# Converting the last two experts' w2 weights during attention, with key tiles repacked and route-stage w2 loads made smaller

A Trainium2 kernel in raw Bass, reviewed for correctness before it was run.

## The reference

~~~python
import numpy as np
import jax
import jax.numpy as jnp
def _softmax(x, axis=-1):
    return jax.nn.softmax(x, axis=axis)
def _gelu(x):
    return jax.nn.gelu(x, approximate=True)
def _silu(x):
    return jax.nn.silu(x)
def _sigmoid(x):
    return jax.nn.sigmoid(x)
def _layernorm(x, axis=-1, eps=1e-05):
    m = jnp.mean(x, axis=axis, keepdims=True)
    v = jnp.var(x, axis=axis, keepdims=True)
    return (x - m) / jnp.sqrt(v + eps)
def _scatter_add(tgt, idx, src, axis=0):
    return tgt.at[idx].add(src)
def _segment_sum(src, seg, n):
    return jax.ops.segment_sum(src, seg, n)
kernel_name = 'mk_adaln_d1_jaxref_r4_66eb12'
def setup_inputs(seed: int=0):
    np.random.seed(seed)
    _w = jnp.asarray
    def _L0_attn_setup():
        import jax, jax.numpy as jnp
        import numpy as np
        D_MODEL = 256
        N_HEADS = 16
        TOP_FACTOR = 5
        key = jax.random.key(seed)
        ks = jax.random.split(key, 9)
        B, L, D = (2, 1024, D_MODEL)
        s = 0.02
        return {'x': jax.random.normal(ks[0], (B, L, D), dtype=jnp.float32), 'Wq': jax.random.normal(ks[1], (D, D), dtype=jnp.float32) * s, 'bq': jnp.zeros((D,), dtype=jnp.float32), 'Wk': jax.random.normal(ks[2], (D, D), dtype=jnp.float32) * s, 'bk': jnp.zeros((D,), dtype=jnp.float32), 'Wv': jax.random.normal(ks[3], (D, D), dtype=jnp.float32) * s, 'bv': jnp.zeros((D,), dtype=jnp.float32), 'Wo': jax.random.normal(ks[4], (D, D), dtype=jnp.float32) * s, 'bo': jnp.zeros((D,), dtype=jnp.float32)}
    _L0_attn_in = _L0_attn_setup()
    def _L0_ffn_setup():
        import jax, jax.numpy as jnp
        import numpy as np
        H, F, E, TOPK = (256, 1024, 8, 2)
        B, S = (4, 256)
        key = jax.random.key(seed)
        ks = jax.random.split(key, 7)
        s_h = 1.0 / np.sqrt(H)
        s_f = 1.0 / np.sqrt(F)
        return {'x': jax.random.normal(ks[0], (B, S, H), dtype=jnp.float32), 'router_w': jax.random.uniform(ks[1], (H, E), jnp.float32, -s_h, s_h), 'router_b': jax.random.uniform(ks[2], (E,), jnp.float32, -s_h, s_h), 'w1': jax.random.uniform(ks[3], (E, H, F), jnp.float32, -s_h, s_h), 'b1': jax.random.uniform(ks[4], (E, F), jnp.float32, -s_h, s_h), 'w2': jax.random.uniform(ks[5], (E, F, H), jnp.float32, -s_f, s_f), 'b2': jax.random.uniform(ks[6], (E, H), jnp.float32, -s_f, s_f)}
    _L0_ffn_in = _L0_ffn_setup()
    _L0_c = _w((lambda *s: np.random.randn(*s).astype(np.float32) * 0.05)(2, 256))
    _L0_wmod = _w((lambda *s: np.random.randn(*s).astype(np.float32) * 0.05)(256, 6 * 256) * 256 ** (-0.5))
    _d = {'L0_attn_x': _L0_attn_in['x'], 'L0_attn_Wq': _L0_attn_in['Wq'], 'L0_attn_bq': _L0_attn_in['bq'], 'L0_attn_Wk': _L0_attn_in['Wk'], 'L0_attn_bk': _L0_attn_in['bk'], 'L0_attn_Wv': _L0_attn_in['Wv'], 'L0_attn_bv': _L0_attn_in['bv'], 'L0_attn_Wo': _L0_attn_in['Wo'], 'L0_attn_bo': _L0_attn_in['bo'], 'L0_ffn_router_w': _L0_ffn_in['router_w'], 'L0_ffn_router_b': _L0_ffn_in['router_b'], 'L0_ffn_w1': _L0_ffn_in['w1'], 'L0_ffn_b1': _L0_ffn_in['b1'], 'L0_ffn_w2': _L0_ffn_in['w2'], 'L0_ffn_b2': _L0_ffn_in['b2'], 'L0_c': _L0_c, 'L0_wmod': _L0_wmod}
    _x0 = _d['L0_attn_x']
    _d['L0_attn_x'] = jax.random.normal(jax.random.fold_in(jax.random.key(seed), 1), (2, 2048, 256), dtype=_x0.dtype)
    del _x0
    return _d
def reference(L0_attn_x, L0_attn_Wq, L0_attn_bq, L0_attn_Wk, L0_attn_bk, L0_attn_Wv, L0_attn_bv, L0_attn_Wo, L0_attn_bo, L0_ffn_router_w, L0_ffn_router_b, L0_ffn_w1, L0_ffn_b1, L0_ffn_w2, L0_ffn_b2, L0_c, L0_wmod):
    def _L0_attn_ref(x, Wq, bq, Wk, bk, Wv, bv, Wo, bo):
        import jax, jax.numpy as jnp
        import numpy as np
        D_MODEL = 256
        N_HEADS = 16
        TOP_FACTOR = 5
        B, L, D = x.shape
        H = N_HEADS
        hd = D // H
        BH = B * H
        top_u = max(1, L // TOP_FACTOR)
        def proj(W, b):
            y = x @ W.T + b
            return y.reshape(B, L, H, hd).transpose(0, 2, 1, 3).reshape(BH, L, hd)
        Q = proj(Wq, bq)
        K = proj(Wk, bk)
        V = proj(Wv, bv)
        query_norms = jnp.linalg.norm(Q, axis=2)
        _, top_idx = jax.lax.top_k(query_norms, top_u)
        Q_sel = jnp.take_along_axis(Q, top_idx[:, :, None], axis=1)
        scale = 1.0 / hd ** 0.5
        scores = jnp.einsum('bud,bld->bul', Q_sel, K) * scale
        attn = jax.nn.softmax(scores, axis=-1)
        out_sel = jnp.einsum('bul,bld->bud', attn, V)
        out_full = jnp.zeros((BH, L, hd), dtype=x.dtype)
        out_full = out_full.at[jnp.arange(BH)[:, None], top_idx].set(out_sel)
        out = out_full.reshape(B, H, L, hd).transpose(0, 2, 1, 3).reshape(B, L, D)
        return out @ Wo.T + bo
    def _L0_ffn_ref(x, router_w, router_b, w1, b1, w2, b2):
        import jax, jax.numpy as jnp
        import numpy as np
        H, F, E, TOPK = (256, 1024, 8, 2)
        B, S = (4, 256)
        bsz, seq, hid = x.shape
        xf = x.reshape(-1, hid)
        T = xf.shape[0]
        logits = xf @ router_w + router_b
        probs = jax.nn.softmax(logits, axis=-1)
        topk_w, topk_i = jax.lax.top_k(probs, TOPK)
        topk_w = topk_w / jnp.sum(topk_w, axis=-1, keepdims=True)
        gates = jnp.zeros((T, E), dtype=x.dtype)
        gates = gates.at[jnp.arange(T)[:, None], topk_i].set(topk_w)
        h = jax.nn.relu(jnp.einsum('th,ehf->tef', xf, w1) + b1)
        y = jnp.einsum('tef,efh->teh', h, w2) + b2
        out = jnp.einsum('te,teh->th', gates, y)
        return out.reshape(bsz, seq, hid)
    x = L0_attn_x
    mod = (_silu(L0_c) @ L0_wmod).reshape(L0_c.shape[0], 6, 1, -1)
    sa, ca, ga, sb, cb, gb = (mod[:, 0], mod[:, 1], mod[:, 2], mod[:, 3], mod[:, 4], mod[:, 5])
    ga = (2 * (ga >= 0) - 1) * jnp.maximum(jnp.abs(ga), 0.25)
    gb = (2 * (gb >= 0) - 1) * jnp.maximum(jnp.abs(gb), 0.25)
    h = _layernorm(x, axis=-1) * (1 + ca) + sa
    x = x + ga * _L0_attn_ref(h, L0_attn_Wq, L0_attn_bq, L0_attn_Wk, L0_attn_bk, L0_attn_Wv, L0_attn_bv, L0_attn_Wo, L0_attn_bo)
    h = _layernorm(x, axis=-1) * (1 + cb) + sb
    x = x + gb * _L0_ffn_ref(h, L0_ffn_router_w, L0_ffn_router_b, L0_ffn_w1, L0_ffn_b1, L0_ffn_w2, L0_ffn_b2)
    return x
_drawn_inputs = setup_inputs
def setup_inputs(seed=0):
    import zlib
    import numpy as np
    out = dict(_drawn_inputs(seed))
    spreads = {'L0_attn_bq': (0.0, 0.8),
     'L0_attn_bk': (0.0, 2.0),
     'L0_attn_bv': (0.0, 0.8),
     'L0_attn_bo': (0.0, 0.321)}
    factors = {'L0_attn_Wq': 8.0,
     'L0_attn_Wk': 8.0,
     'L0_attn_Wv': 8.0,
     'L0_attn_Wo': 8.0,
     'L0_ffn_router_b': 6.604,
     'L0_ffn_b1': 26.458,
     'L0_ffn_b2': 8.0}
    for name, (base, spread) in spreads.items():
        noise = np.random.default_rng([zlib.crc32(name.encode()), seed]).standard_normal(out[name].shape)
        drawn = base * np.exp(spread * noise) if base else spread * noise
        out[name] = jnp.asarray(drawn.astype(out[name].dtype))
    for name, factor in factors.items():
        out[name] = (out[name] * factor).astype(out[name].dtype)
    return out
~~~

## The kernel before

This version passed the check below.

Parts that the change does not touch are left out, as marked.

~~~python
import itertools
from contextlib import ExitStack
import concourse.bass as bass
from concourse import mybir
F32 = mybir.dt.float32
BF16 = mybir.dt.bfloat16
F16 = mybir.dt.float16
I32 = mybir.dt.int32
U32 = mybir.dt.uint32
ALU = mybir.AluOpType
ACT = mybir.ActivationFunctionType
AX = mybir.AxisListType.X
P = 128
B, L, D = 2, 2048, 256
H = 16
HD = D // H
N = B * H
TPB = L // P
NT = B * TPB
KD = D // P
TOP = L // 5
TOPE = TOP + TOP % 2
QT = -(-TOP // P)
QTAIL = TOP - (QT - 1) * P
SCALE = HD ** -0.5
EPS = 1e-5
SEG = 4
SEGL = L // SEG
TERMS = 6
PARTS = 3
HELD = 4
STACK_K = ((0, 3), (3, 2), (5, 1))
KR = TERMS * HD
SLOT_L, SLOT_C = 32, -(-TOP // 32)
GH, GN = 4, N // 4
E, F, TOPK = 8, 1024, 2
FB = F // P
MT = 256
SUB = MT // P
PAIRS_ALL = NT * P * TOPK
WHOLE = -(-(PAIRS_ALL - E * (MT - 1)) // MT)
UNITS = (PAIRS_ALL - WHOLE * MT + E * (P - 1)) // P
UNITS += UNITS % SUB
JOBS = WHOLE + UNITS
TILES = WHOLE + UNITS // SUB
COLS = TILES * SUB
SPLIT = UNITS // SUB
ROWS = B * L
HW = D + TOPK
WSCALE = 256.0
# ... lines 51 to 54 left out
def places(nc, own, block):
# ... lines 56 to 59 left out
    def sem(name):
        sems.append(nc.alloc_semaphore(f"{block}_{name}"))
        return sems[-1]
    own.callback(clear)
    return (lambda name, shape, dt: own.enter_context(nc.sbuf_tensor(f"{block}_{name}", shape, dt)),
            lambda name, shape, dt: own.enter_context(nc.psum_tensor(f"{block}_{name}", shape, dt)),
# ... lines 66 to 85 left out
WCH = 1024
PIECES = 4
# ... lines 88 to 106 left out
def setup_block(nc, ctx, io, cst):
    with ExitStack() as own:
# ... lines 109 to 132 left out
        with nc.Block() as block:
# ... lines 134 to 176 left out
            def _(pe):
                pe.wait_ge(const_done, 3)
                for i in range(3):
                    pe.wait_ge(w_here[i], 16)
                    for k in range(KD):
                        for m in range(KD):
# ... lines 183 to 228 left out
def project_block(nc, ctx, io, cst):
    with ExitStack() as own:
        sb, ps, sem = places(nc, own, "project")
        R, BLK = 4, 4
        NB = NT // BLK
# ... lines 234 to 264 left out
        def unrolled(stages):
            for step in range(NT + len(stages) - 1):
                for s, stage in enumerate(stages):
                    if stage is not None and 0 <= step - s < NT:
                        stage(step - s)
        def last_of_block(stage):
            return lambda t: stage(t // BLK) if t % BLK == BLK - 1 else None
        def save_parts(eng, j, oc):
# ... lines 273 to 276 left out
        with nc.Block() as block:
# ... lines 278 to 292 left out
            def _(dve):
# ... lines 294 to 305 left out
                def norm(t):
                    j, i = divmod(t, BLK)
                    wait(dve, h_ps, t - R + 1)
                    dve.wait_ge(rstd_done, j + 1)
                    dve.tensor_scalar(h[t % R][:, :], x[:, t, :], mv[j % 2][:, i, 0:1], rstd[j % 2][:, i:i + 1], ALU.subtract, ALU.mult).then_inc(h_done, 1)
                    if i == 1 and j + 1 < NB:
                        stats(j + 1)
# ... lines 313 to 325 left out
                FIX = 5
                def modulation(t):
# ... lines 328 to 330 left out
                    for at, j in ((FIX + 1, 0), (FIX + 5, 3)):
                        if t == at:
                            wait(dve, fixed, 1 if j else 0)
                            dve.tensor_scalar(sgn[:, :, :], row(j), 0.0, 2.0, ALU.is_ge, ALU.mult).then_inc(signs, 1)
                        if t == at + 1:
# ... lines 336 to 346 left out
                def last_keys():
# ... lines 348 to 353 left out
                    for oc in range(KD):
                        dve.wait_ge(last_y[oc], 1)
                        dve.wait_ge(last_first[oc], 1)
                        dve.tensor_tensor(krest[oc][:, :], yk[oc][:, :], k3[(NB - 1) % 2][oc][:, 0, :], ALU.subtract).then_inc(last_rest, 1)
                    for oc in range(KD):
                        dve.wait_ge(last_second, oc + 1)
                        dve.tensor_tensor(k3[(NB - 1) % 2][oc][:, 2, :], krest[oc][:, :], k3[(NB - 1) % 2][oc][:, 1, :], ALU.subtract).then_inc(last_third, 1)
                last_keys()
            @block.gpsimd
            def _(pool):
                def heads(a):
                    return a[:, :].rearrange("p (h d) -> p h d", h=H)
                def second(t):
                    pool.wait_ge(part0_done, t + 1)
                    wait(pool, part2_done, t - R + 1)
                    pool.tensor_tensor(heads(rest[t % R]), heads(y[t % R]), q3[t % 8][:, :, 1, :], ALU.subtract).then_inc(rest_done, 1)
                def third(t):
                    pool.wait_ge(part1_done, t + 1)
                    pool.tensor_tensor(q3[t % 8][:, :, 3, :], heads(rest[t % R]), q3[t % 8][:, :, 2, :], ALU.subtract).then_inc(part2_done, 1)
                def second_k(j):
                    for oc in range(KD if j < NB - 1 else 0):
                        pool.wait_ge(yk_done, KD * j + oc + 1)
                        pool.wait_ge(kpart0_done, KD * j + oc + 1)
                        wait(pool, kpart2_done, KD * (j - 1) + oc + 1)
                        pool.tensor_tensor(krest[oc][:, :], yk[oc][:, :], k3[j % 2][oc][:, 0, :], ALU.subtract).then_inc(krest_done, 1)
                def third_k(j):
                    for oc in range(KD if j < NB - 1 else 0):
                        pool.wait_ge(kpart1_done, KD * j + oc + 1)
                        pool.tensor_tensor(k3[j % 2][oc][:, 2, :], krest[oc][:, :], k3[j % 2][oc][:, 1, :], ALU.subtract).then_inc(kpart2_done, 1)
                unrolled([None, None, None, None, None, second, third, last_of_block(second_k), None, last_of_block(third_k)])
            @block.scalar
# ... lines 385 to 468 left out
def select_block(nc, ctx, io, cst):
    with ExitStack() as own:
# ... lines 471 to 476 left out
        BITS = 31
        PAIRS = BITS // 2
# ... lines 479 to 514 left out
        WR = 4
        wraw = [half2[:, 2 * (WR + i) * WCH:2 * (WR + i + 1) * WCH].bitcast(F32) for i in range(WR)]
        w_here, whi_done, scaled_done, wlo_done = [sem(f"w_here{i}") for i in range(WR)], sem("whi_done"), sem("scaled_done"), sem("wlo_done")
        WFIRST, WLAST = 0, E * PIECES // 2
        W, CLEARS = D, 8
        attn = io["attn_d"][0:B * L * H, :].rearrange("r d -> (r d)").rearrange("(c p a w) -> c p a w", c=CLEARS, p=P, w=W)
        with nc.Block() as block:
            @block.sync
            def _(sp):
# ... lines 524 to 530 left out
                for i in range(WFIRST, WLAST):
                    wait(sp, wlo_done, i - WFIRST - WR + 1)
                    sp.dma_start(raw_tile(wraw[i % WR], i), raw_of(io, i)).then_inc(w_here[i % WR], 16)
                sp.dma_start(cst["wo"], io["Wo"].rearrange("(m p) i -> p m i", p=P)).then_inc(const_here, 16)
                sp.dma_start(cst["bo"], io["bo"].rearrange("(a n) -> a n", a=1).broadcast_to([P, D])).then_inc(const_here, 16)
# ... lines 536 to 544 left out
            def _(pool):
# ... lines 546 to 564 left out
                for i in range(WFIRST, WLAST):
                    pool.wait_ge(scaled_done, i - WFIRST + 1)
                    pool.tensor_tensor(weight_part(cst, i, 1), raw_tile(wraw[i % WR], i), weight_part(cst, i, 0), ALU.subtract).then_inc(wlo_done, 1)
            @block.scalar
            def _(act):
                for i in range(WFIRST, WLAST):
                    act.wait_ge(w_here[i % WR], 16 * ((i - WFIRST) // WR + 1))
                    act.activation(weight_part(cst, i, 0), raw_tile(wraw[i % WR], i), ACT.Copy, scale=WSCALE).then_inc(whi_done, 1)
                    act.wait_ge(whi_done, i - WFIRST + 1)
                    act.activation(raw_tile(wraw[i % WR], i), raw_tile(wraw[i % WR], i), ACT.Copy, scale=WSCALE).then_inc(scaled_done, 1)
                act.wait_ge(lanes_ready, 1)
                for g in range(GN):
# ... lines 577 to 672 left out
                        step.n += 1
                    lanes = slice(h * SLOT_L, (h + 1) * SLOT_L)
                    dve.scalar_tensor_tensor(out=cst["tidx"][lanes, :], in0=p_id[lanes, :, SLOT_C - 1, h], scalar=float(H), in1=tailoff[lanes, :],
                                             op0=ALU.mult, op1=ALU.add).then_inc(v_step, 1)
                    step.n += 1
                dve.wait_ge(v_step, step.n)
def attend_block(nc, ctx, io, cst):
    with ExitStack() as own:
        sb, ps, sem = places(nc, own, "attend")
        CH = 512
        NK = L // CH
        FULL = QT - 1
        NA = FULL * NK + 1
        assert NK == 4 and NA == 13 and QTAIL <= 32
        U = 4
        GRP = 4
        VC = 32
        vh = [sb(f"vh{i}", [P, TPB, VC], F32) for i in range(U)]
        kt = [cst["w2"][:, E // 2 + i, 0:FB // 2, :, :].rearrange("p b a n -> p (b a n)").bitcast(BF16) for i in range(U)]
        qt = [sb(f"qt{i}", [P, TOPE], BF16) for i in range(U)]
        qsel = [sb(f"qsel{i}", [P, FULL, HELD * HD], BF16) for i in range(U)]
        qtail = sb("qtail", [P, HELD * HD], BF16)
        half1 = cst["w1"][:, E // 2:, :, :, :].rearrange("p e k a f -> p (e k a f)")
        half2 = cst["w2"][:, E // 2:, :, :, :].rearrange("p e b a n -> p (e b a n)")
        prob = half1[:, 0:2 * TPB * TOP].bitcast(F32).rearrange("p (t q) -> p t q", t=TPB)
        pvs = sb("pvs", [P, TOP], F32)
        mxh = sb("mxh", [P, QT, NK], F32)
        mneg = sb("mneg", [P, QT], F32)
        mpart = sb("mpart", [P, QT, 2], BF16)
        recip = sb("recip", [P, QT], F32)
        outs, otail = cst["outs"], cst["otail"]
        fold = sb("fold", [P, HD + 1], F32)
        idle, idled = [sb(f"idle{i}", [P, 512], F32) for i in range(2)], [sem(f"idled{i}") for i in range(2)]
        p_a = [ps(f"p_a{i}", [P, 512], F32) for i in range(3)]
        p_b = [ps(f"p_b{i}", [P, 512], F32) for i in range(3)]
        p_o = ps("p_o", [P, 512], F32)
        p_m = ps("p_m", [P, 512], F32)
        p_mb = p_m[:, :].bitcast(BF16)
        vh_done, q_ps, q_done, tail_here = sem("vh_done"), sem("q_ps"), sem("q_done"), sem("tail_here")
        k_here, q_here = [sem(f"k_here{i}") for i in range(U)], [sem(f"q_here{i}") for i in range(U)]
        a_ps, a_done, mrow_ps, mrow_done = sem("a_ps"), sem("a_done"), sem("mrow_ps"), sem("mrow_done")
        b_ps, prob_done, pv_ps, pvs_done, out_ps, out_done = sem("b_ps"), sem("prob_done"), sem("pv_ps"), sem("pvs_done"), sem("out_ps"), sem("out_done")
        scattered, tail_out = [sem("scattered0"), sem("scattered1")], sem("tail_out")
        fold_done, pads_done, mxh_done, g_step, v_step, read_done = sem("fold_done"), sem("pads_done"), sem("mxh_done"), sem("g_step"), sem("v_step"), sem("read_done")
        VSTEP = 4
        vn = cst["v"].rearrange("p i b (h d) -> p i (b h) d", h=H)
        def tile_bank(j):
            return p_a[0] if j == 0 else p_b[(j - 1) % 3]
        def chunk_bank(a):
            return p_a[a % 3] if a < 6 else p_a[(a + 1) % 3]
        q_bank = p_a[2]
        def steps(eng, run):
            for c in range(U):
                run(c, c)
            with eng.Fori(1, N // U - 1) as i:
                for c in range(U):
                    run(U * i + c, c)
            for c in range(U):
                run(N - U + c, c)
        def has(n):
            return not isinstance(n, int) or 0 <= n < N
        with nc.Block() as block:
            @block.sync
            def _(sp):
                def load_k(n, u):
                    wait(sp, b_ps, TPB * (n - U + 1))
                    rows = io["k3_d"][bass.ds(n, 1)].rearrange("a r d l -> (a r d) l")
                    for at, count in STACK_K:
                        sp.dma_start(kt[u][at * HD:(at + count) * HD, :], rows[0:count * HD, :]).then_inc(k_here[u], 16)
                steps(sp, load_k)
            @block.gpsimd
            def _(pool):
                def gather_chunk(n, c):
                    pool.indirect_dma_start(out=qsel[n % U][:, c, :], out_offset=None, in_=io["q3_d"],
                                            in_offset=bass.IndirectOffsetOnAxis(ap=cst["idx"][:, n, c:c + 1], axis=0)).then_inc(q_here[n % U], 16)
                def gather(n):
                    wait(pool, q_ps, n - U + 1)
                    for c in range(FULL):
                        gather_chunk(n, c)
                def gather_tails(g):
                    wait(pool, q_ps, GH * g)
                    pool.indirect_dma_start(out=qtail[:, :], out_offset=None, in_=io["q3_d"],
                                            in_offset=bass.IndirectOffsetOnAxis(ap=cst["tidx"][:, g:g + 1], axis=0)).then_inc(tail_here, 16)
                def spread_v(n):
                    wait(pool, pv_ps, GRP * (n - U + 1))
                    pool.tensor_copy(vh[n % U][:, :, 0:HD], vn[:, :, n, :]).then_inc(vh_done, 1)
                def scatter_chunk(n, c):
                    pool.indirect_dma_start(out=io["attn_d"], out_offset=bass.IndirectOffsetOnAxis(ap=cst["idx"][:, n, c:c + 1], axis=0),
                                            in_=outs[n % 2][:, c, :], in_offset=None).then_inc(scattered[n % 2], 16)
                TURNS = (7, 9, 11, 13, 15, 17, 19)
                rows = itertools.count()
                def space():
                    i = next(rows)
                    wait(pool, idled[i % 2], i // 2)
                    pool.memset(idle[i % 2][:, :], 0.0).then_inc(idled[i % 2], 1)
                def turn(n, at):
                    space()
                    wait(pool, a_done, min(NA * (n + 1) + TURNS[at], NA * N))
                def scatter_tails(g):
                    pool.wait_ge(out_done, GH * (g + 1))
# ... lines 773 to 815 left out
            def _(dve):
# ... lines 817 to 822 left out
                    step = Chain(dve, v_step, VSTEP * n)
                    dve.tensor_copy(mxh[0:QTAIL, QT - 1, 1:2], mxh[32:32 + QTAIL, QT - 1, 0:1])
                    dve.tensor_copy(mxh[0:QTAIL, QT - 1, 2:3], mxh[64:64 + QTAIL, QT - 1, 0:1])
                    step(dve.tensor_copy(mxh[0:QTAIL, QT - 1, 3:4], mxh[96:96 + QTAIL, QT - 1, 0:1]))
                    step(dve.tensor_reduce(mneg[:, :], mxh[:, :, :], AX, ALU.max, negate=True))
                    wait(dve, mrow_ps, n)
                    step(dve.tensor_copy(mpart[:, :, 0], mneg[:, :]))
                    step(dve.tensor_tensor(mpart[:, :, 1], mneg[:, :], mpart[:, :, 0], ALU.subtract))
                    assert step.n == VSTEP
                def finish(n, u):
                    dve.wait_ge(out_ps, n + 1)
                    wait(dve, scattered[u % 2], 16 * FULL * (n // 2))
                    f = p_o[:, 0:QT * 32].rearrange("p (c w) -> p c w", w=32)
                    dve.reciprocal(recip[:, :], f[:, :, HD]).then_inc(read_done, 1)
                    dve.wait_ge(read_done, n + 1)
                    dve.tensor_tensor(outs[u % 2][:, :, :], f[:, 0:FULL, 0:HD], recip[:, 0:FULL].unsqueeze(2).broadcast_to([P, FULL, HD]), ALU.mult)
                    dve.tensor_tensor(otail[32 * u:32 * u + QTAIL, bass.ds(n // U, 1), :], f[0:QTAIL, FULL:QT, 0:HD],
                                      recip[0:QTAIL, FULL:QT].unsqueeze(2).broadcast_to([QTAIL, 1, HD]), ALU.mult).then_inc(out_done, 1)
                dve.memset(mxh[:, :, :], -3e38).then_inc(mxh_done, 1)
                for u in range(U):
                    dve.memset(kt[u][KR:KR + 32, :], 1.0)
                    dve.memset(vh[u][:, :, HD + 1:VC], 0.0)
                    last = dve.memset(vh[u][:, :, HD], 1.0)
                dve.memset(otail[:, :, :], 0.0).then_inc(pads_done, 1)
                dve.wait_ge(mxh_done, 1)
                dve.wait_ge(pads_done, 1)
                for a in range(NA):
                    maximum(0, a)
                minus_maximum(0)
                for a in range(6):
                    maximum(1, a)
                def run(n, u):
                    for j in range(1, 15):
                        if j <= 7 and has(n + 1):
                            maximum(n + 1, j + 5)
                        if j >= 9 and has(n + 2):
                            maximum(n + 2, j - 9)
                        if j == 6 and has(n - 1):
                            finish(n - 1, (u - 1) % U)
                        if j == 7 and has(n + 1):
                            minus_maximum(n + 1)
                steps(dve, run)
                finish(N - 1, U - 1)
            @block.scalar
            def _(act):
                def queries(n, u):
                    act.wait_ge(q_ps, n + 1)
                    wait(act, b_ps, TPB * (n - U + 1))
                    act.activation(qt[u][0:KR, 0:TOP], q_bank[0:KR, 0:TOP], ACT.Copy).then_inc(q_done, 1)
                def max_rows(n, u):
                    act.wait_ge(mrow_ps, n + 1)
                    act.activation(qt[u][KR:KR + 2, 0:TOP], p_mb[KR:KR + 2, 0:TOP], ACT.Copy).then_inc(mrow_done, 1)
                def probability(n, j):
                    act.wait_ge(b_ps, TPB * n + j + 1)
                    wait(act, pv_ps, GRP * (n - 1) + j // GRP + 1)
                    act.activation(prob[:, j, :], tile_bank(j)[:, 0:TOP], ACT.Exp, scale=SCALE).then_inc(prob_done, 1)
                def products(n):
                    act.wait_ge(pv_ps, GRP * (n + 1))
                    wait(act, out_ps, n)
                    act.activation(pvs[:, :], p_o[:, 0:TOP], ACT.Copy).then_inc(pvs_done, 1)
                for n in range(3):
                    queries(n, n)
                max_rows(0, 0)
                def run(n, u):
                    for j in range(TPB):
                        probability(n, j)
# ... lines 889 to 897 left out
            def _(pe):
# ... lines 899 to 910 left out
                def bank_of_chunk_free(n, a):
                    if a < 2:
                        wait(pe, a_done, NA * (n - 1) + 12 + a)
                    elif a == 2:
                        pe.wait_ge(q_done, min(n + 2, N) if isinstance(n, int) else n + 2)
                    elif a < 6 or a > 8:
                        pe.wait_ge(a_done, NA * n + a - 2)
# ... lines 918 to 967 left out
                for a in range(NA):
                    if a == 2:
                        pe.wait_ge(q_done, 1)
                    elif a > 2:
                        pe.wait_ge(a_done, a - 2 if a < 6 or a > 8 else a - 1)
                    scores_chunk(0, 0, a)
                pe.wait_ge(a_done, 11)
# ... lines 975 to 982 left out
                pe.wait_ge(fold_done, 1)
                def run(n, u):
                    pe.wait_ge(mrow_done, n + 1)
                    for j in range(TPB):
# ... lines 987 to 1011 left out
def route_block(nc, ctx, io, cst):
    with ExitStack() as own:
        kept = lambda name, shape, dt: own.enter_context(nc.sbuf_tensor(name, shape, dt))
        logit = kept("logit", [P, NT, E], F32)
        GROUPS = 4
        GE = NT * TOPK // GROUPS
# ... lines 1018 to 1037 left out
        rstd = [sb(f"rstd2{i}", [P, 1], F32) for i in range(2)]
        p_t = [ps(f"p_t{i}", [P, 512], F32) for i in range(2)]
        p_y = [ps(f"p_y{i}", [P, 512], F32) for i in range(2)]
        p_h = [ps(f"p_h{i}", [P, 512], F32) for i in range(2)]
        p_l = [ps(f"p_l{i}", [P, 512], F32) for i in range(2)]
        mod = cst["mod"]
        row = lambda b, j: mod[:, bass.ds(b, 1), j * D:(j + 1) * D].rearrange("p a d -> p (a d)")
        ain_here = [sem(f"ain_here{i}") for i in range(4)]
        xin_here = [sem(f"xin_here{i}") for i in range(4)]
        at_ps, at_done, y_ps, xb_done, x2_done, x2_saved = sem("at_ps"), sem("at_done"), sem("y_ps"), sem("xb_done"), sem("x2_done"), [sem(f"x2_saved{i}") for i in range(4)]
        mv_done, sd_done, xn_done, h2_done, h2_ps, h2t_done = sem("mv_done"), sem("sd_done"), sem("xn_done"), sem("h2_done"), sem("h2_ps"), sem("h2t_done")
        stats_turn, made = sem("stats_turn"), sem("made")
        l_ps, l_done, g_step = sem("l_ps"), sem("l_done"), sem("g_step")
        wraw = [sb(f"wraw{i}", [P, WCH], F32) for i in range(2)]
        whi_done, wlo_done = [sem(f"whi_done{i}") for i in range(2)], [sem(f"wlo_done{i}") for i in range(2)]
        w_here = [sem(f"w_here{i}") for i in range(2)]
        WFIRST = E * PIECES // 4
        raw1 = io["w1"].rearrange("e (k p) f -> p (e k) f", p=P)
        raw2 = io["w2"].rearrange("e (s b p) n -> p (e s) b n", p=P, s=2)
        parts1 = cst["w1"].rearrange("p e k a f -> p (e k) a f")
        parts2 = cst["w2"].rearrange("p e (s b) a n -> p (e s) b a n", s=2)
        def piece(c):
            return wraw[0][:, :] if c == 1 else wraw[1][:, :].rearrange("p (b n) -> p b n", n=D)
        def part_of(t, c, part):
            at = bass.ds(WFIRST + t // 4, 1)
            if c == 1:
                return parts1[:, at, part, :].rearrange("p a f -> p (a f)")
            return parts2[:, at, :, part, :].rearrange("p a b n -> p (a b) n")
        scattered = sem("scattered")
        wt_ps, wt_done, res_step, norm_step = sem("wt_ps"), sem("wt_done"), sem("res_step"), sem("norm_step")
        attn = io["attn_d"][0:B * L * H, :].rearrange("(t p h) d -> t p (h d)", p=P, h=H)
        xv = io["x"].rearrange("b (t p) d -> (b t) p d", p=P)
        x2v = io["out"].rearrange("b (t p) d -> (b t) p d", p=P)
        h2v = io["h2_d"].rearrange("(t p) w -> t p w", p=P)[:, :, 0:D]
        h2_saved = [sem(f"h2_saved{i}") for i in range(4)]
        with nc.Block() as block:
            @block.sync
            def _(sp):
                LATE = 8
                def load(t, c):
                    wait(sp, at_ps, t - 3)
                    if isinstance(t, int) and t == LATE:
                        sp.wait_ge(scattered, 16 * QT)
                    sp.dma_start(ain[c][:, :], attn[bass.ds(t, 1)].rearrange("a p d -> (a p) d")).then_inc(ain_here[c], 16)
                    wait(sp, x2_done, t - 3)
                    sp.dma_start(xin[c][:, :], xv[bass.ds(t, 1)].rearrange("a p d -> (a p) d")).then_inc(xin_here[c], 16)
                    if c % 2:
                        wait(sp, wlo_done[c // 2], t // 4)
                        at = bass.ds(WFIRST + t // 4, 1)
                        if c == 1:
                            sp.dma_start(wraw[0][:, :].rearrange("p (a f) -> p a f", a=1), raw1[:, at, :]).then_inc(w_here[0], 16)
                        else:
                            sp.dma_start(wraw[1][:, :].rearrange("p (b n) -> p b n", n=D), raw2[:, at, :, :].rearrange("p a b n -> p (a b) n")).then_inc(w_here[1], 16)
                def save(t, c):
                    sp.wait_ge(x2_done, t + 1)
                    sp.dma_start(x2v[bass.ds(t, 1)].rearrange("a p d -> (a p) d"), x2[c][:, :]).then_inc(x2_saved[c], 16)
                def save_h(t, c):
                    sp.wait_ge(h2_done, t + 1)
                    sp.dma_start(h2v[bass.ds(t, 1)].rearrange("a p d -> (a p) d"), h2[c][:, :]).then_inc(h2_saved[c], 16)
                pipeline(sp, [load, None, None, None, save, None, None, save_h])
                for c in range(4):
                    sp.wait_ge(h2_saved[c], 16 * NT // 4)
                    sp.wait_ge(x2_saved[c], 16 * NT // 4)
            @block.tensor
            def _(pe):
                for k in range(KD):
                    for m in range(KD):
                        pe.transpose(p_t[0][:, k * D + m * P:k * D + (m + 1) * P], wo[:, m, k * P:(k + 1) * P], cst["ident"][:, :])
                pe.transpose(p_t[1][:, 0:E * FB], b1n[:, :], cst["ident"][0:E * FB, 0:E * FB]).then_inc(wt_ps, 1)
                pe.wait_ge(wt_done, 1 + B)
                def turn(t, c):
# ... lines 1109 to 1133 left out
            def _(act):
                act.wait_ge(wt_ps, 1)
                act.activation(cst["b1t"][:, :], p_t[1][:, 0:E * FB], ACT.Copy).then_inc(wt_done, 1)
                def copy_at(t, c):
                    act.wait_ge(at_ps, t + 1)
                    wait(act, y_ps, t - 1)
                    act.activation(at[c % 2][:, :], p_t[c % 2][:, 0:D], ACT.Copy).then_inc(at_done, 1)
                    if c % 2:
                        act.wait_ge(w_here[c // 2], 16 * (t // 4 + 1))
                        act.activation(part_of(t, c, 0), piece(c), ACT.Copy, scale=WSCALE).then_inc(whi_done[c // 2], 1)
                def deviation(t, c):
                    act.wait_ge(mv_done, t + 1)
# ... lines 1146 to 1153 left out
            def _(pool):
# ... lines 1155 to 1170 left out
                def scatter_last(c):
                    n, g = N - 1, GN - 1
                    rows, at = (cst["otail"][:, g, :], cst["tidx"][:, g:g + 1]) if c == QT - 1 else (cst["outs"][n % 2][:, c, :], cst["idx"][:, n, c:c + 1])
                    pool.indirect_dma_start(out=io["attn_d"], out_offset=bass.IndirectOffsetOnAxis(ap=at, axis=0), in_=rows, in_offset=None).then_inc(scattered, 16)
                def bias(t, c):
                    pool.wait_ge(xin_here[c], 16 * (t // 4 + 1))
                    pool.tensor_tensor(xin[c][:, :], xin[c][:, :], boga[:, bass.ds(t // TPB, 1), :].rearrange("p a d -> p (a d)"), ALU.add).then_inc(xb_done, 1)
                    if isinstance(t, int) and t < QT:
                        scatter_last(t)
# ... lines 1180 to 1188 left out
            def _(dve):
# ... lines 1190 to 1204 left out
                def low_part(t, c):
                    if c % 2:
                        dve.wait_ge(whi_done[c // 2], t // 4 + 1)
                        dve.scalar_tensor_tensor(out=part_of(t, c, 1), in0=piece(c), scalar=WSCALE, in1=part_of(t, c, 0),
                                                 op0=ALU.mult, op1=ALU.subtract).then_inc(wlo_done[c // 2], 1)
                def normal(t, c):
                    one = Chain(dve, norm_step, t)
                    dve.wait_ge(sd_done, t + 1)
                    wait(dve, h2_done, t - 1)
                    one(dve.reciprocal(rstd[c % 2][:, :], sd[c % 2][:, :]))
                    dve.tensor_scalar(xn[c % 2][:, :], x2[c][:, :], mv[c][:, 0:1], rstd[c % 2][:, 0:1], ALU.subtract, ALU.mult).then_inc(xn_done, 1)
                def add_rb(t, c):
                    dve.wait_ge(l_ps, t + 1)
                    dve.tensor_tensor(logit[:, bass.ds(t, 1), :].rearrange("p a e -> p (a e)"), p_l[c % 2][:, 0:E], rb[:, :], ALU.add).then_inc(l_done, 1)
                pipeline(dve, [None, low_part, residual, normal, None, None, None, add_rb])
        tiles.close()
        with ExitStack() as mine:
            sb, ps, sem = places(nc, mine, "slots")
            SH = [P, NT, E]
# ... lines 1224 to 1237 left out
            NE = NT * TOPK
# ... lines 1239 to 1261 left out
            SPREAD = 2
            flat = lambda a: a[:, :, :].rearrange("p a b -> p (a b)")
            with nc.Block() as block:
# ... lines 1265 to 1296 left out
                def _(dve):
# ... lines 1298 to 1309 left out
                    dve.tensor_tensor(both[:, :, :], oh[0][:, :, :], oh[1][:, :, :], ALU.add).then_inc(both_done, 1)
                    dve.tensor_tensor(dl[:, :], m[1][:, :], m[0][:, :], ALU.subtract).then_inc(dl_done, 1)
                    dve.wait_ge(both_done, 1)
                    step(dve.scalar_tensor_tensor(out=l2[:, :, :], in0=both[:, :, :], scalar=0.0, in1=wide(row_id[:, :]), op0=ALU.is_equal, op1=ALU.mult))
# ... lines 1314 to 1402 left out
def expert_block(nc, ctx, io, cst):
    with ExitStack() as own:
        sb, ps, sem = places(nc, own, "expert")
        XB = 2
# ... lines 1407 to 1423 left out
        G = FB // 2
# ... lines 1425 to 1431 left out
        def expert_of(eng, j, split, s):
            return eng.value_load(cst["expert"][0:1, bass.ds(SUB * j + s if split else j + UNITS - SPLIT, 1)], min_val=0, max_val=E - 1)
        def steps(eng, body):
            first, last = SPLIT + 1, TILES - 2
            assert SPLIT % 2 == 1 and TILES % 2 == 0 and SPLIT > 4 and last > first
# ... lines 1437 to 1450 left out
        with nc.Block() as block:
            @block.sync
            def _(sp):
                def fetch(j):
                    e = [expert_of(sp, j, True, s) for s in range(SUB)]
                    for g in range(G):
# ... lines 1457 to 1459 left out
                        for s in range(SUB):
                            sp.dma_start(wu[g][:, s, :, :], cst["w1"][:, bass.ds(e[s], 1), :, :, g * MT:(g + 1) * MT].rearrange("p a k c f -> p (a k c) f")).then_inc(wu_here[g], 16)
                fetch(0)
                with sp.Fori(1, SPLIT) as j:
# ... lines 1464 to 1467 left out
            def _(pool):
# ... lines 1469 to 1476 left out
                def scatter(j, u, split):
                    wait(pool, y_saved[1 - u], 16 * SUB * ((j + u) // 2))
                    for s in range(SUB):
                        pool.wait_ge(y_done, SUB * j + (s + 1 if split or isinstance(j, int) and j == TILES - 1 else SUB))
                        if split and s:
                            pool.wait_ge(y_saved[u], 16 * (SUB * ((j - u) // 2) + s))
# ... lines 1483 to 1495 left out
            def _(pe):
# ... lines 1497 to 1504 left out
                def hidden(j, u, g, e, split):
                    if g == 0:
                        pe.wait_ge(xlo_done, j + 1)
                    wait(pe, relu_done, FB * (j - 1) + 2 * (g + 1))
                    if split:
                        pe.wait_ge(wu_here[g], 16 * SUB * (j + 1))
# ... lines 1511 to 1562 left out
            def _(act):
# ... lines 1564 to 1582 left out
                def late(j, s):
                    wait(act, gbr_done, SUB * (j - 1) + s + 1)
                    act.activation(gbp[s][:, :], gb(1), ACT.Copy, scale=cst["batch"][:, 1, bass.ds(SUB * j + s, 1)]).then_inc(gbp_done, 1)
                high(0, 0)
                steps(act, body)
# ... lines 1588 to 1590 left out
            def _(dve):
                def finish(j, u, s, split):
# ... lines 1593 to 1597 left out
                    b2 = row_of(cst["b2"][:, bass.ds(e, 1), :], D)
                    dve.scalar_tensor_tensor(out=ys[u][:, s, :], in0=p_2[s][:, 0:D], scalar=1.0 / WSCALE, in1=b2, op0=ALU.mult, op1=ALU.add).then_inc(low_done if split else sum_done, 1)
                    if split:
                        dve.wait_ge(low_done, SUB * j + s + 1)
                        dve.scalar_tensor_tensor(out=ys[u][:, s, :], in0=p_2[s][:, D:2 * D], scalar=1.0 / WSCALE, in1=ys[u][:, s, :], op0=ALU.mult, op1=ALU.add).then_inc(sum_done, 1)
                    dve.wait_ge(gbp_done, SUB * j + s + 1)
                    wait(dve, y_done, SUB * (j - 1) + s + 1)
                    dve.scalar_tensor_tensor(out=gbr[s][:, :], in0=gb(0), scalar=cst["batch"][:, 0, bass.ds(SUB * j + s, 1)], in1=gbp[s][:, :], op0=ALU.mult, op1=ALU.add).then_inc(gbr_done, 1)
                    dve.wait_ge(sum_done, SUB * j + s + 1)
                    dve.wait_ge(gbr_done, SUB * j + s + 1)
                    dve.scalar_tensor_tensor(out=ys[u][:, s, :], in0=ys[u][:, s, :], scalar=gate[u][:, s:s + 1], in1=gbr[s][:, :], op0=ALU.mult, op1=ALU.mult).then_inc(y_done, 1)
                def rows_of(j, u):
                    wait(dve, x_here[u], 16 * SUB * ((j - u) // 2))
                    dve.tensor_copy(take[u][:, :], cst["take"][:, bass.ds(SUB * j, SUB)]).then_inc(take_done, 1)
                def low(j, u):
                    dve.wait_ge(xhi_done, j + 1)
                    dve.tensor_tensor(xlo[u][:, :, :], p_x[:, :, :], xhi[u][:, :, :], ALU.subtract).then_inc(xlo_done, 1)
                def gates(j, u):
                    dve.wait_ge(xlo_done, j + 1)
                    dve.tensor_tensor(both[u][:, :, :], xs[u][:, :, D:HW], cst["pick"][:, bass.ds(SUB * j, SUB), :], ALU.mult).then_inc(both_done, 1)
                    dve.wait_ge(both_done, j + 1)
                    wait(dve, y_done, SUB * (j - 1))
# ... lines 1620 to 1642 left out
def build_program(nc, io):
    with ExitStack() as ctx:
        sb = lambda name, shape, dt: ctx.enter_context(nc.sbuf_tensor(name, shape, dt))[:]
        io["attn_d"] = nc.dram_tensor("attn_d", (B * L * H + P, HD), F32).ap()
        io["h2_d"] = nc.dram_tensor("h2_d", (B * L, HW), F32).ap()
        io["q3_d"] = nc.dram_tensor("q3_d", (B * L * H + P, HELD * HD), BF16).ap()
        io["k3_d"] = nc.dram_tensor("k3_d", (N, PARTS, HD, L), BF16).ap()
        cst = dict(ident=sb("ident", [P, P], F32), identb=sb("identb", [P, P], BF16), eps=sb("eps", [P, 1], F32))
        cst.update(mod=sb("mod", [P, B, 4 * D], F32), idx=sb("idx", [P, N, QT - 1], U32), tidx=sb("tidx", [P, N // 4], U32))
        with ExitStack() as att:
            persist = lambda name, shape: ctx.enter_context(nc.sbuf_tensor(name, shape, F32))
            cst.update(outs=[persist(f"outs{i}", [P, QT - 1, HD]) for i in range(2)], otail=persist("otail", [P, N // 4, HD]))
            with ExitStack() as pre:
                right = lambda name, shape, dt: pre.enter_context(nc.sbuf_tensor(name, shape, dt, side="right"))[:]
                cst.update(v=att.enter_context(nc.sbuf_tensor("v", [P, TPB, B, D], F32, side="right"))[:])
# ... lines 1658 to 1661 left out
                with ExitStack() as early:
                    sb = lambda name, shape, dt: early.enter_context(nc.sbuf_tensor(name, shape, dt))[:]
# ... lines 1664 to 1669 left out
                sb = lambda name, shape, dt: ctx.enter_context(nc.sbuf_tensor(name, shape, dt))[:]
# ... lines 1671 to 1674 left out
        sb = lambda name, shape, dt: ctx.enter_context(nc.sbuf_tensor(name, shape, dt))[:]
# ... lines 1676 to 1679 left out
_INS = {"x": "L0_attn_x", "Wq": "L0_attn_Wq", "bq": "L0_attn_bq", "Wk": "L0_attn_Wk", "bk": "L0_attn_bk",
# ... lines 1681 to 1683 left out
def kernel(**inputs):
# ... lines 1685 to 1689 left out
    for short, name in _INS.items():
        a = np.ascontiguousarray(inputs[name])
        arrays[f"in_{name}"] = a
        io[short] = nc.dram_tensor(f"in_{name}", a.shape, mybir.dt.from_np(a.dtype), kind="ExternalInput").ap()
    io["out"] = nc.dram_tensor("out_x", (B, L, D), F32, kind="ExternalOutput").ap()
# ... lines 1695 to 1698 left out
~~~

## The change

The change moves part of the expert weight preparation out of the route stage and into the tail of the attention stage, where VectorE has slack. The four key tiles are packed into the w2 space of experts 4 and 5, which frees experts 6 and 7. Their w2 halves are loaded, and then scaled by `WSCALE` and split into a high and a low part during the last two heads, using spare w1 space and not-yet-filled w2 space for the raw fp32 data. The route stage then only has w2 of experts 4 and 5 left, so it loads quarter-expert pieces over the same eight trips.

~~~diff
--- before.py
+++ after.py
@@ -687,14 +687,19 @@
         U = 4
         GRP = 4
         VC = 32
         vh = [sb(f"vh{i}", [P, TPB, VC], F32) for i in range(U)]
-        kt = [cst["w2"][:, E // 2 + i, 0:FB // 2, :, :].rearrange("p b a n -> p (b a n)").bitcast(BF16) for i in range(U)]
+        EARLY = 4
+        place = lambda e, s: cst["w2"][:, e, s * FB // 2:(s + 1) * FB // 2, :, :]
+        kt = [place(E // 2 + i // 2, i % 2).rearrange("p b a n -> p (b a n)").bitcast(BF16) for i in range(U)]
         qt = [sb(f"qt{i}", [P, TOPE], BF16) for i in range(U)]
         qsel = [sb(f"qsel{i}", [P, FULL, HELD * HD], BF16) for i in range(U)]
         qtail = sb("qtail", [P, HELD * HD], BF16)
         half1 = cst["w1"][:, E // 2:, :, :, :].rearrange("p e k a f -> p (e k a f)")
-        half2 = cst["w2"][:, E // 2:, :, :, :].rearrange("p e b a n -> p (e b a n)")
+        stage = half1[:, 2 * TPB * TOP:2 * TPB * TOP + 2 * WCH].bitcast(F32)
+        free = [place(E - 2 + i // 2, i % 2) for i in range(EARLY)]
+        raw = [stage, *(free[i].rearrange("p b a n -> p (b a n)").bitcast(F32) for i in (2, 3)), stage]
+        w_here, whi_done, wlo_done = [sem(f"w_here{i}") for i in range(EARLY)], sem("whi_done"), sem("wlo_done")
         prob = half1[:, 0:2 * TPB * TOP].bitcast(F32).rearrange("p (t q) -> p t q", t=TPB)
         pvs = sb("pvs", [P, TOP], F32)
         mxh = sb("mxh", [P, QT, NK], F32)
         mneg = sb("mneg", [P, QT], F32)
@@ -720,8 +725,9 @@
             return p_a[0] if j == 0 else p_b[(j - 1) % 3]
         def chunk_bank(a):
             return p_a[a % 3] if a < 6 else p_a[(a + 1) % 3]
         q_bank = p_a[2]
+        SPLIT_AT = ((N - 2, 9), (N - 2, 12), (N - 1, 1), (N - 1, 8))
         def steps(eng, run):
             for c in range(U):
                 run(c, c)
             with eng.Fori(1, N // U - 1) as i:
@@ -738,9 +744,19 @@
                     wait(sp, b_ps, TPB * (n - U + 1))
                     rows = io["k3_d"][bass.ds(n, 1)].rearrange("a r d l -> (a r d) l")
                     for at, count in STACK_K:
                         sp.dma_start(kt[u][at * HD:(at + count) * HD, :], rows[0:count * HD, :]).then_inc(k_here[u], 16)
-                steps(sp, load_k)
+                def load_weight(i):
+                    at = io["w2"].rearrange("e (s b p) n -> p e s b n", p=P, s=2)[:, E - 2 + i // 2, i % 2, :, :]
+                    sp.dma_start(raw[i].rearrange("p (b n) -> p b n", n=D), at).then_inc(w_here[i], 16)
+                def run(n, u):
+                    load_k(n, u)
+                    if isinstance(n, int) and n == N - 1:
+                        for i in range(EARLY - 1):
+                            load_weight(i)
+                steps(sp, run)
+                sp.wait_ge(wlo_done, 1)
+                load_weight(EARLY - 1)
             @block.gpsimd
             def _(pool):
                 def gather_chunk(n, c):
                     pool.indirect_dma_start(out=qsel[n % U][:, c, :], out_offset=None, in_=io["q3_d"],
@@ -837,8 +853,14 @@
                     dve.wait_ge(read_done, n + 1)
                     dve.tensor_tensor(outs[u % 2][:, :, :], f[:, 0:FULL, 0:HD], recip[:, 0:FULL].unsqueeze(2).broadcast_to([P, FULL, HD]), ALU.mult)
                     dve.tensor_tensor(otail[32 * u:32 * u + QTAIL, bass.ds(n // U, 1), :], f[0:QTAIL, FULL:QT, 0:HD],
                                       recip[0:QTAIL, FULL:QT].unsqueeze(2).broadcast_to([QTAIL, 1, HD]), ALU.mult).then_inc(out_done, 1)
+                def split_weight(i):
+                    dve.wait_ge(w_here[i], 16)
+                    dve.tensor_scalar(free[i][:, :, 0, :], raw[i].rearrange("p (b n) -> p b n", n=D), WSCALE, None, ALU.mult).then_inc(whi_done, 1)
+                    dve.wait_ge(whi_done, i + 1)
+                    dve.scalar_tensor_tensor(out=free[i][:, :, 1, :], in0=raw[i].rearrange("p (b n) -> p b n", n=D), scalar=WSCALE,
+                                             in1=free[i][:, :, 0, :], op0=ALU.mult, op1=ALU.subtract).then_inc(wlo_done, 1)
                 dve.memset(mxh[:, :, :], -3e38).then_inc(mxh_done, 1)
                 for u in range(U):
                     dve.memset(kt[u][KR:KR + 32, :], 1.0)
                     dve.memset(vh[u][:, :, HD + 1:VC], 0.0)
@@ -860,8 +882,10 @@
                         if j == 6 and has(n - 1):
                             finish(n - 1, (u - 1) % U)
                         if j == 7 and has(n + 1):
                             minus_maximum(n + 1)
+                        if isinstance(n, int) and (n, j) in SPLIT_AT:
+                            split_weight(SPLIT_AT.index((n, j)))
                 steps(dve, run)
                 finish(N - 1, U - 1)
             @block.scalar
             def _(act):
@@ -1052,18 +1076,17 @@
         whi_done, wlo_done = [sem(f"whi_done{i}") for i in range(2)], [sem(f"wlo_done{i}") for i in range(2)]
         w_here = [sem(f"w_here{i}") for i in range(2)]
         WFIRST = E * PIECES // 4
         raw1 = io["w1"].rearrange("e (k p) f -> p (e k) f", p=P)
-        raw2 = io["w2"].rearrange("e (s b p) n -> p (e s) b n", p=P, s=2)
+        raw2 = io["w2"].rearrange("e (s b p) n -> p (e s) b n", p=P, s=4)
         parts1 = cst["w1"].rearrange("p e k a f -> p (e k) a f")
-        parts2 = cst["w2"].rearrange("p e (s b) a n -> p (e s) b a n", s=2)
+        parts2 = cst["w2"].rearrange("p e (s b) a n -> p (e s) b a n", s=4)
         def piece(c):
-            return wraw[0][:, :] if c == 1 else wraw[1][:, :].rearrange("p (b n) -> p b n", n=D)
+            return wraw[0][:, :] if c == 1 else wraw[1][:, 0:WCH // 2].rearrange("p (b n) -> p b n", n=D)
         def part_of(t, c, part):
-            at = bass.ds(WFIRST + t // 4, 1)
             if c == 1:
-                return parts1[:, at, part, :].rearrange("p a f -> p (a f)")
-            return parts2[:, at, :, part, :].rearrange("p a b n -> p (a b) n")
+                return parts1[:, bass.ds(WFIRST + t // 4, 1), part, :].rearrange("p a f -> p (a f)")
+            return parts2[:, bass.ds(2 * WFIRST + t // 4, 1), :, part, :].rearrange("p a b n -> p (a b) n")
         scattered = sem("scattered")
         wt_ps, wt_done, res_step, norm_step = sem("wt_ps"), sem("wt_done"), sem("res_step"), sem("norm_step")
         attn = io["attn_d"][0:B * L * H, :].rearrange("(t p h) d -> t p (h d)", p=P, h=H)
         xv = io["x"].rearrange("b (t p) d -> (b t) p d", p=P)
@@ -1082,13 +1105,12 @@
                     wait(sp, x2_done, t - 3)
                     sp.dma_start(xin[c][:, :], xv[bass.ds(t, 1)].rearrange("a p d -> (a p) d")).then_inc(xin_here[c], 16)
                     if c % 2:
                         wait(sp, wlo_done[c // 2], t // 4)
-                        at = bass.ds(WFIRST + t // 4, 1)
                         if c == 1:
-                            sp.dma_start(wraw[0][:, :].rearrange("p (a f) -> p a f", a=1), raw1[:, at, :]).then_inc(w_here[0], 16)
+                            sp.dma_start(wraw[0][:, :].rearrange("p (a f) -> p a f", a=1), raw1[:, bass.ds(WFIRST + t // 4, 1), :]).then_inc(w_here[0], 16)
                         else:
-                            sp.dma_start(wraw[1][:, :].rearrange("p (b n) -> p b n", n=D), raw2[:, at, :, :].rearrange("p a b n -> p (a b) n")).then_inc(w_here[1], 16)
+                            sp.dma_start(piece(c), raw2[:, bass.ds(2 * WFIRST + t // 4, 1), :, :].rearrange("p a b n -> p (a b) n")).then_inc(w_here[1], 16)
                 def save(t, c):
                     sp.wait_ge(x2_done, t + 1)
                     sp.dma_start(x2v[bass.ds(t, 1)].rearrange("a p d -> (a p) d"), x2[c][:, :]).then_inc(x2_saved[c], 16)
                 def save_h(t, c):
~~~

## The check

The check is the build for the chip, then a run in the instruction-level simulator with its race detector on. The run must end, and the outputs must be finite and agree with the reference within bounds. The ways it can end:

A. it passes
B. a data race: two accesses to the same memory (SBUF, PSUM or DRAM) that nothing orders, a PSUM bank conflict among them
C. a semaphore race: a wait that different increments can meet, or an increment or clear that is not ordered with a wait and can change what the wait sees
D. deadlock or hang: instructions wait on each other for ever, whether the build finds the cycle, the simulator stops, or the run times out
E. NaN or inf turns up in an output or on the way
F. wrong values: finite, but they differ from the reference by more than the check allows
G. a read of memory that was never written or still holds another tile's data, or an access out of bounds
H. the build refuses the kernel: no space, an operand or instruction that the hardware rules do not allow, or a check of the builder such as low-precision accumulation
I. the chip stops the program with an error

## The review, before the run

**Placement.** `place(e, s)` covers 4·2·256 = 2048 16-bit elements, which is exactly L for `kt` and 1024 fp32 for a raw piece. `kt[0..3]` sits at (4,0), (4,1), (5,0), (5,1), and `free[0..3]` at (6,0), (6,1), (7,0), (7,1), so they are disjoint. `prob` ends at 2·16·409 = 13088 and `stage` ends at 15136, inside the 16384 elements of `half1`. The start is a multiple of 4 bytes within the tensor. Safe.

**Coverage.** Route indexes quarters `2 * WFIRST + t // 4` = 16..23, which are experts 4 and 5. Attention covers experts 6 and 7. Source `(s b p)` and destination `(s b)` agree for s=2 and s=4. `piece(3)` is [P, 2, 256] on every side. Part 0 is high and part 1 is low, as before. Safe.

**Numerics.** The arithmetic matches the old split: scale by 256, round, then subtract. w2 lies within ±1/32, so scaled values stay within ±8. Safe.

**Semaphores.** Each `w_here[i]` gets one DMA of 16 and one wait for 16. `whi_done` and `wlo_done` rise only from VectorE. `sp.wait_ge(wlo_done, 1)` orders the second fill of `stage` after both reads of split 0. The last `n` values are Python ints outside `Fori`, so every `SPLIT_AT` entry fires once, with j = 9, 12, 1, 8 inside range(1, 15).

**Deadlock.** The first three loads follow `load_k(31)`, which needs `b_ps` ≥ 16·28 = 448. At (30, 9) VectorE has already reduced all chunks of head 31, so it holds nothing those loads need. Load 3 needs only split 0. Safe.

**Block ends.** The last low part has no explicit waiter. The old code also left its last `wlo_done` and `out_done` producers to the block boundary, so this is no new risk.

**Reuse of raw space on VectorE.** `raw` is `[stage, free[2], free[3], stage]`, so outputs overwrite earlier raw inputs:
- Split 1 reads `raw[1]`, which is the memory of `free[2]`. Split 2 writes `free[2]`.
- Split 2 reads `raw[2]`, which is `free[3]`. Split 3 writes `free[3]`.

At n=30, j=9..14 the `maximum(n + 2, ...)` calls vanish because has(32) is false. At n=31, j=1 there is no maximum either. VectorE therefore runs splits 0, 1 and 2 back to back.

The low-part `scalar_tensor_tensor` of split 1 reads `free[2]` and raises `wlo_done` to 2. The next data instruction is split 2's `tensor_scalar` into `free[2][:, :, 0, :]`. Between them stands only `dve.wait_ge(w_here[2], 16)`. That DMA was issued by SyncE without regard to split 1, so it proves nothing about that read. Nothing waits for `wlo_done` ≥ 2.

The `whi_done` wait inside split 1 covers only the high-part read. Split 3 is better placed: `finish(30)` runs in between and waits on `read_done` from a later VectorE instruction.

Program order on one engine might be accepted for a write after a read. The surrounding kernel suggests that it is not:
- expert `finish` waits `y_done` before rewriting `gbr[s]`, which VectorE itself last read;
- expert `gates` waits `y_done` before rewriting the gate buffer;
- project `second` waits on the pool's own `part2_done` before rewriting `rest`;
- `space()` waits on `idled` before repeating its own memset;
- select's ScalarE code waits `whi_done` before scaling its raw tile in place.

No visible same-engine overwrite goes without such a wait. Split 1's low read against split 2's high write is the first, and it deserves the least trust. A fix would be `dve.wait_ge(wlo_done, i)` before the high write.

**Build.** `tensor_scalar` with a None second scalar, integer indices on the 5-D views and the fp32 bitcasts look regular. The removed `half2` has no visible use left in attention.

Chances: A 0.32, B 0.57, C 0.02, D 0.02, E 0.01, F 0.02, G 0.01, H 0.03, I 0.00.

Forecast: B

## The result

The version failed with a data race.

~~~text
RaceCondition: Single-core race (core 0)
WRITE(w2) without proper synchronization with prior op READ(w2) which is DVE instruction #1115, but this WRITE is only synchronized with DVE instructions through #1114.
Prior Instruction I-4825 : DVE TensorScalarPtr wait:S[attend_whi_done]>=2 out=[dt.float16@w2_set+26880:[[32768, 128], [512, 4], [1, 256]]] in=[dt.float32@w2_set+14336:[[16384, 128], [1, 1024]], 256, dt.float16@w2_set+26624:[[32768, 128], [512, 4], [1, 256]]] op0=AluOpType.mult reverse0=False op1=AluOpType.subtract reverse1=False apply_transpose=False is_tensor_scalar_addr=False is_scalar_tensor_tensor=True is_tensor_tensor_scan=False negate_second_output=False  update:S[attend_wlo_done]++1
Current Instruction I-4827 : DVE TensorScalarPtr wait:S[attend_w_here2]>=16 out=[dt.float16@w2_set+28672:[[32768, 128], [512, 4], [1, 256]]] in=[dt.float32@w2_set+15360:[[16384, 128], [1, 1024]], 256] op0=AluOpType.mult reverse0=False op1=AluOpType.bypass reverse1=False apply_transpose=False is_tensor_scalar_addr=False is_scalar_tensor_tensor=False is_tensor_tensor_scan=False negate_second_output=False  update:S[attend_whi_done]++1
~~~

## The repair

A later version passed the same check. Against the failing version:

~~~diff
--- before.py
+++ after.py
@@ -850,18 +850,20 @@
                     wait(dve, scattered[u % 2], 16 * FULL * (n // 2))
                     f = p_o[:, 0:QT * 32].rearrange("p (c w) -> p c w", w=32)
                     dve.reciprocal(recip[:, :], f[:, :, HD]).then_inc(read_done, 1)
                     dve.wait_ge(read_done, n + 1)
                     dve.tensor_tensor(outs[u % 2][:, :, :], f[:, 0:FULL, 0:HD], recip[:, 0:FULL].unsqueeze(2).broadcast_to([P, FULL, HD]), ALU.mult)
                     dve.tensor_tensor(otail[32 * u:32 * u + QTAIL, bass.ds(n // U, 1), :], f[0:QTAIL, FULL:QT, 0:HD],
                                       recip[0:QTAIL, FULL:QT].unsqueeze(2).broadcast_to([QTAIL, 1, HD]), ALU.mult).then_inc(out_done, 1)
                 def split_weight(i):
                     dve.wait_ge(w_here[i], 16)
+                    if i >= 2:
+                        dve.wait_ge(wlo_done, i)
                     dve.tensor_scalar(free[i][:, :, 0, :], raw[i].rearrange("p (b n) -> p b n", n=D), WSCALE, None, ALU.mult).then_inc(whi_done, 1)
                     dve.wait_ge(whi_done, i + 1)
                     dve.scalar_tensor_tensor(out=free[i][:, :, 1, :], in0=raw[i].rearrange("p (b n) -> p b n", n=D), scalar=WSCALE,
                                              in1=free[i][:, :, 0, :], op0=ALU.mult, op1=ALU.subtract).then_inc(wlo_done, 1)
                 dve.memset(mxh[:, :, :], -3e38).then_inc(mxh_done, 1)
                 for u in range(U):
                     dve.memset(kt[u][KR:KR + 32, :], 1.0)
                     dve.memset(vh[u][:, :, HD + 1:VC], 0.0)
                     last = dve.memset(vh[u][:, :, HD], 1.0)
~~~

## Why

**The fault.** The raw fp32 pieces are laid over output space that a later split fills: `raw = [stage, *(free[i].rearrange("p b a n -> p (b a n)").bitcast(F32) for i in (2, 3)), stage]`. So `raw[1]` is the memory of `free[2]`, and `raw[2]` is the memory of `free[3]`. In `split_weight(i)` the raw piece is read twice, once by `tensor_scalar` for the high part and once by `scalar_tensor_tensor` for the low part. Split 2 writes over what split 1 reads.

**The offsets.** One partition of w2 holds 8·8·2·256 = 32768 16-bit elements, 4096 per expert.
- `free[1]` starts at 6·4096 + 2048 = 26624. The prior instruction writes at 26880, its low part, and takes its high part from 26624. It also reads fp32 offset 14336, which is 28672 in 16-bit elements, or 7·4096: `free[2]`. With `S[attend_whi_done]>=2` this is split 1's low part.
- The current instruction waits for `S[attend_w_here2]>=16` and writes at 28672, the high part of `free[2]`. It reads fp32 offset 15360, which is 30720, `raw[2]` in `free[3]`. This is split 2's high part.

**The order of events.** Split 1 stands at (30, 12) and split 2 at (31, 1). At n=30 with j=13 and 14, `has(n + 2)` asks for head 32 and is false. At n=31 with j=1, `has(n + 1)` is false too. VectorE therefore issues no other data instruction between the two splits.

The last wait on VectorE's own progress is `dve.wait_ge(whi_done, i + 1)` inside split 1, with the value 2. It proves that split 1's high part is finished, and nothing later. That fits the message that the write is synchronized only through #1114 while the read is #1115. The wait on `w_here[2]` proves a DMA that SyncE issued after `load_k(31)`, with no regard to split 1. No instruction waited for `wlo_done` to reach 2.

**The repair.** The lines `if i >= 2:` and `dve.wait_ge(wlo_done, i)` put that wait before the high write. At i=2 it waits for 2, so the low parts of splits 0 and 1 have completed. Only VectorE raises `wlo_done`, once per split and in order, so the value cannot be reached in another way. This orders the memory accesses themselves, so it is a cure and does not merely quiet the checker. It cannot block for ever, because the awaited instruction precedes it on the same engine and does not depend on it.

At i=3 the wait for 3 orders split 2's low read of `free[3]` before split 3's high write. That pair was probably ordered already: `finish(30)` runs at (31, 6), between the splits at j=1 and j=8, and waits on `read_done` from a VectorE instruction issued after split 2. No run of a version with the wait at i=2 alone is shown.

Splits 0 and 1 need no such wait. They write `free[0]` and `free[1]`, which no split uses as raw space, and the second filling of `stage` is guarded by `sp.wait_ge(wlo_done, 1)`.

The other printed lines of the repair are context. The route-stage quarter pieces and the repacked `kt` tiles play no part in this failure, and the later version passed with them.

## On a chip

What is shown does not settle whether this does harm on a chip. The Trainium skill, "VectorE: DVE Perf Modes", says that a next instruction that is not held may start early and measures stale same-engine reads after writes, but it gives no measurement of a write overtaking an earlier instruction's reads. If that happened here, some of the low part of the second half of expert 6's w2 would be computed from overwritten raw data.

## The review in hindsight

The review named the racing pair that the tool reported, split 1's low read against split 2's high write, and chose the right letter. The deciding step was to map `raw` onto `free`, and then to ask what each wait proves: `whi_done` covers only the high read, and `w_here[2]` covers only a DMA. Counting out which `maximum` calls vanish near the last head showed that no other VectorE instruction helps, and the proposed wait on `wlo_done` is the repair at i=2.

One sentence claims more than was worked out: "No visible same-engine overwrite goes without such a wait." `finish` rewrites `recip` after waits on `out_ps` and `scattered` only, so its order must come through other instructions, and the review did not trace that. The five places it quoted were argument enough.

## What to carry to other kernels

When raw input is staged in space that a later step fills with output, list every read of the raw piece and find a wait that covers each of them before the first overwriting write. A wait on the first of two readers proves nothing about the second, and a wait on a DMA's semaphore proves nothing about the engine's own earlier instructions unless the DMA's issuer already knew them complete, by a wait or an explicit drain. The race detector demanded this order here even between two VectorE instructions with no other data instruction between them, for a write after a read. Check the last loop trips by hand, because work that elsewhere separates two steps may drop out there.
